# A change to a kernel

A Trainium2 kernel in Tile for eight cores. Each change is traced through the code before it is run; then its result is given, and at the end why.

## The inputs

From the reference program:

~~~python
kernel_name = 'mk_conv_preact_d1_conv_nhwc256_de0d3d'
~~~

The reference program's inputs, by name, type and shape, before any split over the cores:

~~~text
x: bfloat16 [4, 64, 64, 256]
L0_conv_coarse: bfloat16 [4, 32, 32, 256]
L0_conv_attend_w: bfloat16 [256, 256]
L0_conv_select_w: bfloat16 [256, 256]
L0_conv_offset_w: bfloat16 [512, 512]
L0_conv_om_w: bfloat16 [3, 3, 512, 216]
L0_conv_om_b: bfloat16 [216]
L0_conv_dcn_w: bfloat16 [3, 3, 256, 256]
L0_conv_dcn_b: bfloat16 [256]
~~~

## The kernel

This version passes the check below. Parts that the changes do not touch are left out, as marked.

~~~python
from contextlib import ExitStack
import ml_dtypes
import numpy as np
import concourse.bass as bass
import concourse.tile as tile
from concourse import mybir
from concourse.libnrt import (
    PhysicalAddress,
    get_dma_mask_from_physical,
    logical_to_physical_core_id,
)
BF = mybir.dt.bfloat16
F32 = mybir.dt.float32
U16 = mybir.dt.uint16
ALU = mybir.AluOpType
ACTF = mybir.ActivationFunctionType
PSUM = bass.MemoryType.PSUM
SP = mybir.EngineType.SP
POOL = mybir.EngineType.Pool
H = W = 64
C = 256
NG, NK = 8, 9
GK = NG * NK
HALF_ROWS = 32
TROWS, TCOLS = 50, 42
REACH = 8
WROWS = 24
WIN = WROWS * TCOLS
IDX_MAX = 22 * TCOLS + 40
FCOLS = 66
FMAX = 64 * FCOLS + 64
MAGIC = 12582912.0
NBLK = 8
OMS = 216 // 8
UPC = 6 * 64 + 6 * 32
def input_shard_spec():
    b = ("core_a", "core_b")
    return {
        "x": (b, None, None, None),
        "L0_conv_coarse": (b, None, None, None),
        "L0_conv_om_w": (None, None, None, ("core_a", "core_b", "hbm")),
    }
def _consts():
    bf = ml_dtypes.bfloat16
    p = np.arange(128)
    eye = np.eye(128, dtype=np.float32)
    perm = (p[:, None] == ((p % 8) * 16 + p // 8)[None, :]).astype(np.float32)
    mats = np.concatenate([eye, -TCOLS * perm, -perm], axis=1).astype(bf)
    hx = np.zeros((32, 64), np.float32)
    for u in range(64):
        i = u // 2
        o = i - 1 if u % 2 == 0 else i + 1
        hx[i, u] += 0.75
        hx[min(max(o, 0), 31), u] += 0.25
    def up_matrix(shift, lo, hi, first):
        m = np.zeros((4, 32, 6, 64), np.float32)
        n = np.zeros((4, 32, 6, 32), np.float32)
        for j in range(6):
            u = shift + j
            if u < lo or u >= hi:
                continue
            i = u // 2
            o = i - 1 if u % 2 == 0 else i + 1
            if lo == 0:
                o = min(max(o, 0), 31)
            for row, wt in ((i, 0.75), (o, 0.25)):
                m[row - first, :, j, :] += wt * hx
                n[row - first, :, j, :] += wt * np.eye(32, dtype=np.float32)
        return np.concatenate([m.reshape(128, 384), n.reshape(128, 192)], axis=1)
    mid = up_matrix(1 + 2 * 8, -100, 200, 8)
    ups = np.zeros((2, 2, 128, UPC), np.float32)
    ups[0, 0] = up_matrix(-3, 0, 64, 0)
    ups[1, 0] = mid
    ups[0, 1] = mid
    ups[1, 1] = up_matrix(32 + 27, 0, 64, 28)
    ups = np.concatenate([np.stack([mid, mid])[:, None], ups], axis=1)
    ups = ups.transpose(0, 2, 1, 3).reshape(2, 128, 3 * UPC).astype(bf)
    tab = np.zeros((2, 128, 20), np.float32)
    for h in range(2):
        for q in range(8):
# ... lines 81 to 84 left out
        tab[h, :, 11] = 1 - h
        ky = np.minimum(p // 8, 8) // 3 - 1
        for blk in range(8):
            rb, s = blk // 2, blk % 2
            start = 32 * h + 8 * rb + ky - REACH
            colbase = -1 if s == 0 else 23
            tab[h, :, 12 + blk] = IDX_MAX - ((63 - start) * TCOLS + 63 - colbase)
    grp = (p[:, None] // 8 == p[None, :] // 8).astype(np.float32) / (8.0 * H * W)
    kc = np.zeros((1, 216), np.float32)
    for ch in range(144):
        k = (ch // 2) % 9
        kc[0, ch] = (k // 3 - 1) if ch % 2 == 0 else (k % 3 - 1)
    hup = np.zeros((4, 32, 3, 2, 4, 32), np.float32)
    for kx in range(3):
        for sd in range(2):
            for c in range(32):
                u = 32 * sd + c + kx - 1
                if 0 <= u < 64:
                    for r in range(4):
                        hup[r, :, kx, sd, r, c] = hx[:, u]
    pair = np.zeros((8, 128, 8), np.float32)
    for r in range(8):
        pair[r, :, r // 2 * 2 : r // 2 * 2 + 2] = 1.0
    bc = np.zeros((128, 3, 128), np.float32)
    for k3 in range(3):
        for g in range(8):
            bc[(3 * k3 + 2) * 8 + g, k3, g * 16 : g * 16 + 16] = 1.0
    return mats, ups, tab, grp, kc.astype(bf), pair, hup.reshape(128, 768).astype(bf), bc.astype(bf)
def kernel(tc, ins, outs):
    nc = tc.nc
    V, A, P, T, S = nc.vector, nc.scalar, nc.gpsimd, nc.tensor, nc.sync
    x, coarse = ins["x"], ins["L0_conv_coarse"]
    out = outs[0]
    mats_np, ups_np, tab_np, grp_np, kc_np, pair_np, hup_np, bc_np = _consts()
    mats_d = nc.inline_tensor(mats_np, name="c_mats")
    ups_d = nc.inline_tensor(ups_np, name="c_ups")
    tab_d = nc.inline_tensor(tab_np, name="c_tab")
    grp_d = nc.inline_tensor(grp_np, name="c_grp")
    pair_d = nc.inline_tensor(pair_np, name="c_pair")
    hup_d = nc.inline_tensor(hup_np, name="c_hup")
    bc_d = nc.inline_tensor(bc_np, name="c_bc")
    kc_d = nc.inline_tensor(kc_np, name="c_kc")
    group = [list(range(8))]
    recv = nc.dram_tensor("recv", [4, H, W, C], BF, kind="Internal")
    recv_far = nc.dram_tensor("recv_far", [4, H, W, C], BF, kind="Internal")
    iscr = [nc.dram_tensor(f"iscr{b}", [GK, 16, 32], U16, kind="Internal") for b in range(NBLK)]
    spid = S.partition_id()
    h = S.snap(spid % 2)
    with ExitStack() as top:
        const = top.enter_context(tc.tile_pool(name="const", bufs=1))
        wk = top.enter_context(tc.tile_pool(name="wk", bufs=1))
        wp3 = top.enter_context(tc.tile_pool(name="wp3", bufs=1))
        psp = top.enter_context(tc.tile_pool(name="psp", bufs=1, space=PSUM))
        mats = const.tile([128, 384], BF, name="mats")
        ident, mrow, mcol = mats[:, 0:128], mats[:, 128:256], mats[:, 256:384]
        tab = const.tile([128, 20], F32, name="tab")
        brow = const.tile([128, 216], BF, name="brow")
        ones = const.tile([128, 128], BF, name="ones")
        dcnb = const.tile([128, 2], BF, name="dcnb")
        sel = const.tile([128, 2, C], BF, name="sel")
        tabs = [
            const.tile([128, TROWS, TCOLS, 2], BF, name="tabL"),
            const.tile([128, TROWS, TCOLS, 2], BF, name="tabR"),
        ]
        Wf = const.tile([128, 2, 8, 2 * 9 * OMS], BF, name="Wf")
        Wd = const.tile([128, 9, 2, C], BF, name="Wd")
        xs = const.tile([128, 3, 2, 2, 34, 32], BF, name="xs")
        cv = const.tile([128, 2, 34, 32], BF, name="cv")
        zs = const.tile([128, 8, 8, 3, OMS], BF, name="zs")
        hup = const.tile([128, 3, 2, 128], BF, name="hup")
        fcx = const.tile([128, 16, C], BF, name="fcx")
        small = const.tile([128, 64], F32, name="small")
        bcast = const.tile([128, 3, 128], BF, name="bcast")
        reach = const.tile([128, 2 * NBLK], F32, name="reach")
        reachs = const.tile([128, 8, 1], F32, name="reachs")
        reach1 = const.tile([128, 1], F32, name="reach1")
        far = const.tile([128, 1], BF, name="far")
        farn = const.tile([128, 1], mybir.dt.int32, name="farn")
        def bank(name="ps"):
            return psp.tile([128, 512], F32, name=name, tag="ps", bufs=3)
        def dpbank():
            return psp.tile([128, 512], F32, name="z", tag="dp", bufs=2)
        def zhalf(q, half, z, eng=A):
            n = 0
            for c in range(2):
                for ky in range(3):
# ... lines 171 to 179 left out
                    n += 1
            (A.copy if eng is A else V.tensor_copy)(zs[:, q, 4 * half : 4 * half + 4].rearrange("p r k m -> p (r k m)"), z[:, 0 : 12 * OMS])
        def zquad(q):
            for half in range(2):
                zhalf(q, half, bank("z"))
        def conv_tile(b, t, om):
            rb, s = b // 2, b % 2
            o = om[:, t, 0:216]
            T.matmul(o, ones[:], brow[:], start=True, stop=False)
            for kx in range(3):
                T.matmul(o, hup[:, kx, s, :], zs[:, 2 * rb + t, :, kx, :], start=False, stop=False)
            for kt in range(2):
                for k in range(9):
                    r = 8 * rb + 4 * t + k // 3
                    l = xs[:, k % 3, kt, s, r : r + 4, :].rearrange("p r c -> p (r c)")
                    w0 = (kt * 9 + k) * OMS
                    T.matmul(o, l, Wf[:, 0, :, w0 : w0 + OMS], start=False, stop=kt == 1 and k == 8)
        def new_om():
            return psp.tile([128, 2, 256], F32, name="om", tag="om", bufs=2)
        class Prep:
            def __init__(self, b, om, whole=None):
                self.b, self.om, self.whole = b, om, whole
            def farthest(self):
                for i in range(2):
                    past = wk.tile([128, 2, 144], BF, name="past")
                    A.activation(
                        past[:],
                        self.om[:, :, 0:144],
                        ACTF.Relu,
                        bias=small[:, 40:41],
                        scale=1.0 - 2 * i,
                        accum_out=reach[:, 2 * self.b + i : 2 * self.b + i + 1],
                    )
            def coords_u(self, t):
                b, om = self.b, self.om
                rb, s = b // 2, b % 2
                if t == 0:
                    self.u = wk.tile([128, 2, GK, 2], F32, name="u")
                uv = self.u[:].rearrange("p t (k g) y -> p t k g y", g=NG)
                q = om[:, t, 0:144].rearrange("p (g k y) -> p k g y", k=NK, y=2)
                A.activation(uv[:, t, :, :, 0], q[:, :, :, 0], ACTF.Relu, bias=tab[:, 2 * rb + t : 2 * rb + t + 1])
                A.activation(uv[:, t, :, :, 1], q[:, :, :, 1], ACTF.Relu, bias=tab[:, 8 + s : 9 + s])
            def coords_v(self):
                self.v = wk.tile([128, 2, GK, 2], F32, name="v")
                A.activation(self.v[:], self.u[:], ACTF.Relu, bias=small[:, 32:33], scale=-1.0)
                self.m = wk.tile([128, 2, GK], BF, name="m")
                A.activation(
                    self.m[:].rearrange("p t (k g) -> p t k g", g=NG),
                    self.om[:, :, 144:216].rearrange("p t (g k) -> p t k g", k=NK),
                    ACTF.Sigmoid,
                )
            def coords(self):
                self.coords_u(0)
                self.coords_u(1)
                self.coords_v()
            def round(self):
                r = wk.tile([128, 2, GK, 2], F32, name="r")
                V.tensor_scalar(r[:], self.v[:], -0.5, MAGIC, ALU.add, ALU.add)
                self.nn = wk.tile([128, 2, 2, GK], BF, name="nn")
                A.activation(
                    self.nn[:].rearrange("p t y e -> p t e y"), r[:], ACTF.Identity, bias=small[:, 33:34]
                )
            def index(self):
                b, nn, row = self.b, self.nn, mrow
                origin, top = tab[0:GK, 12 + b : 13 + b], 35
                if self.whole is not None:
                    row, origin, top = self.whole, small[0:GK, 39:40], 37
                ip = bank("ip")
                for t in range(2):
                    o = ip[0:GK, 0:256].rearrange("p (l h) -> p l h", h=16)[:, :, 8 * t : 8 * t + 8]
                    T.matmul(o, nn[:, t, 0], row, start=True, stop=False)
                    T.matmul(o, nn[:, t, 1], mcol, start=False, stop=True)
                sidx = wk.tile([GK, 16, 16], F32, name="sidx")
                A.activation(
                    sidx[:],
                    ip[0:GK, 0:256].rearrange("p (l h) -> p l h", h=16),
                    ACTF.Relu,
                    bias=origin,
                    scale=-1.0,
                )
                self.ixt = wk.tile([GK, 16, 2, 16], U16, name="ixt")
                for y in range(2):
                    A.activation(
                        self.ixt[:, :, y], sidx[:], ACTF.Relu, bias=small[0:GK, top + y : top + y + 1], scale=-1.0
                    )
            def index_store(self, q=S):
                q.dma_start(out=iscr[self.b][:], in_=self.ixt[:].rearrange("e l y i -> e l (y i)"))
            def index_direct(self, n):
                self.ix = wk.tile([128, NK, 32], U16, name="ix", bufs=2)
                for k in range(n):
                    S.dma_start(
                        out=self.ix[:, k, :], in_=self.ixt[NG * k : NG * k + NG].rearrange("g l y i -> g l (y i)")
                    )
            def index_load(self, lo=0):
                if lo == 0:
                    self.ix = wk.tile([128, NK, 32], U16, name="ix", bufs=2)
                S.dma_start(
                    out=self.ix[:, lo:], in_=iscr[self.b][NG * lo :].rearrange("(k g) l i -> (g l) k i", g=NG)
                )
            def frac(self):
                self.fr = wk.tile([128, 2, 2, GK], BF, name="fr")
                nv = self.nn[:].rearrange("p t y e -> p t e y")
                V.tensor_tensor(self.fr[:].rearrange("p t y e -> p t e y"), self.v[:], nv, ALU.subtract)
            def wy0(self):
                self.wy = wk.tile([128, 2, 2, GK], BF, name="wy")
                V.tensor_tensor(self.wy[:, :, 0], self.m[:], self.fr[:, :, 0], ALU.mult)
            def wy1(self):
                V.tensor_tensor(self.wy[:, :, 1], self.m[:], self.wy[:, :, 0], ALU.subtract)
            def w40(self):
                self.w4 = wk.tile([128, 2, 2, 2, GK], BF, name="w4")
                fx = self.fr[:, :, 1].unsqueeze(2).broadcast_to([128, 2, 2, GK])
                V.tensor_tensor(self.w4[:, :, 0], self.wy[:], fx, ALU.mult)
            def w41(self):
                V.tensor_tensor(self.w4[:, :, 1], self.wy[:], self.w4[:, :, 0], ALU.subtract)
            def weights(self):
                self.frac()
                self.wy0()
                self.wy1()
                self.w40()
                self.w41()
            def weights_t(self, both=False):
                self.wT = wk.tile([GK, 2, 512, 2], BF, name="wT", bufs=2)
                for y in range(2):
                    wp = bank("wp")
                    for xx in range(2):
                        for t in range(2):
                            o = wp[0:GK].rearrange("p (n x) -> p n x", x=2)[:, 128 * t : 128 * t + 128, xx]
                            T.matmul(o, self.w4[:, t, xx, y], ident, start=True, stop=True)
                    (V.tensor_copy if both and y else A.copy)(
                        self.wT[:, y], wp[0:GK].unsqueeze(2).broadcast_to([GK, 512, 2])
                    )
        def load_x(b):
            for t in range(2):
                r = 8 * (b // 2) + 4 * t
                S.dma_start(
                    out=fcx[:, 2 * b + t, :],
                    in_=x[0, bass.ds(h * 32 + r, 4), 32 * (b % 2) : 32 * (b % 2) + 32, :],
                )
        preps = {}
        w3s = {}
        def load_w(j):
            b, k3 = j // 3, j % 3
            if b >= NBLK:
                return
            w3 = w3s[j] = wp3.tile([128, 3, 2048], BF, name="w3", bufs=3)
            wT = preps[b].wT
            for kk in range(2 if j in by_pe else 3):
                k = 3 * k3 + kk
                S.dma_start(
                    out=w3[:, kk],
                    in_=wT[NG * k : NG * k + NG]
                    .rearrange("g y n d -> g (y n d)")
                    .unsqueeze(1)
                    .broadcast_to([NG, 16, 2048]),
                )
        by_pe = (15, 17, 18, 20, 21, 22, 23)
        def expand(j):
            if j not in by_pe:
                return
            for y in range(2):
                wp = bank("wx")
                T.matmul(wp[:], bcast[0:GK, j % 3, :], preps[j // 3].wT[:, y, 0:512, 0], start=True, stop=True)
                A.copy(
                    w3s[j][:, 2, 1024 * y : 1024 * y + 1024].rearrange("p (n d) -> p n d", d=2),
                    wp[:].unsqueeze(2).broadcast_to([128, 512, 2]),
                )
        with ExitStack() as st:
            sp = st.enter_context(tc.tile_pool(name="start", bufs=1))
            attw = sp.tile([128, 2, C], BF, name="attw")
            offx = sp.tile([128, 2, 512], BF, name="offx")
            offc = sp.tile([128, 2, 512], BF, name="offc")
            omw = sp.tile([128, 9, 4 * OMS], BF, name="omw")
            wmine = sp.tile([128, 2, 2 * 9 * OMS], BF, name="wmine")
            selT = sp.tile([128, 2, C], BF, name="selT")
            grp = sp.tile([128, 128], F32, name="grp")
            mfb = sp.tile([128, 2], BF, name="mfb")
            part = sp.tile([128, 4], F32, name="part")
            parts = sp.tile([128, 8, 4], F32, name="parts")
            picked = sp.tile([128, 4, 8], F32, name="picked")
            pair = sp.tile([128, 8], F32, name="pair")
            xo = sp.tile([128, 16, 258], BF, name="xo")
            xh = sp.tile([128, C], BF, name="xh")
            sp.tile([128, 2480], BF, name="pad")
            xT = sp.tile([128, 2, 34, W], BF, name="xT")
            dg = sp.tile([128, 2, 128], F32, name="dg")
            AT = sp.tile([128, 4, 512], BF, name="AT")
            sp.tile([128, 2304], BF, name="pad2")
            cg = sp.tile([128, 3, C], BF, name="cg")
            ups = sp.tile([128, 2, UPC], BF, name="ups")
# ... lines 369 to 375 left out
            V.memset(brow[:], 0.0)
            V.memset(small[:, 32:33], 65.0)
            V.memset(small[:, 33:34], -MAGIC)
            V.memset(small[:, 40:41], 1.0 - REACH)
            V.memset(small[:, 22:24], -0.5)
            V.memset(small[:, 35:36], float(IDX_MAX))
            V.memset(small[:, 36:37], float(IDX_MAX + TCOLS))
            V.memset(xo[:, :, 0:1], 1.0)
            V.memset(xo[:, :, 257:258], 1.0)
# ... lines 385 to 390 left out
            def load_coarse(g):
                mul, off = first_row[g]
                S.dma_start(
                    out=cgs[g],
                    in_=coarse[0, bass.ds(h * mul + off, 4), :, :].rearrange("r w c -> (r w) c"),
                )
            def load_ups(v):
                S.dma_start(
                    out=upm[v],
                    in_=ups_d[bass.ds(h, 1), :, v * UPC : v * UPC + UPC].rearrange("o p n -> (o p) n"),
                )
            S.dma_start(out=sel[:], in_=ins["L0_conv_select_w"].rearrange("(t p) f -> p t f", p=128))
            A.dma_start(out=mats[:], in_=mats_d[:, :])
            S.dma_start(out=offx[:], in_=offw[0:256, :].rearrange("(t p) f -> p t f", p=128))
            A.dma_start(out=omw[:], in_=ins["L0_conv_om_w"].rearrange("a b (p m) f -> p (a b) (m f)", m=4))
# ... lines 406 to 408 left out
            for j in range(2):
                S.dma_start(out=xo[:, 8 * j : 8 * j + 8, 1:257], in_=xown[:, 8 * j : 8 * j + 8, :])
            A.activation(small[:, 34:35], small[:, 32:33], ACTF.Sigmoid)
            load_coarse(1)
            load_ups(1)
# ... lines 414 to 424 left out
            for f in range(2):
                ps = bank()
                for c in range(2):
                    T.matmul(ps[:, c * 128 : c * 128 + 128], sel[:, c, f * 128 : f * 128 + 128], ident, start=True, stop=True)
                V.tensor_copy(selT[:, f, :], ps[:, 0:256])
            for m in range(4):
                ps = bank()
                for f in range(2):
                    T.matmul(ps[:, 0:256], offx[:, f, m:512:4], selT[:, f, :], start=f == 0, stop=f == 1)
                (A.copy if m % 2 else V.tensor_copy)(AT[:, m, 0:256], ps[:, 0:256])
            with tc.collective(replica_groups=group, shared_outs=[Wf[:], parts[:]], sems=3) as wcc:
                for half in range(2):
                    if half == 1:
                        for m in range(4):
                            ps = bank()
                            for c in range(2):
                                T.matmul(
                                    ps[:, c * 128 : c * 128 + 128], offc[:, c, m:512:4], ident, start=True, stop=True
                                )
                            if m % 2:
                                A.mul(AT[:, m, 256:512], ps[:, 0:256], 2.0)
                            else:
                                V.tensor_scalar(AT[:, m, 256:512], ps[:, 0:256], 2.0, None, ALU.mult)
                    for c in range(2):
                        kt = 2 * half + c
                        ps = bank()
                        for m in range(4):
# ... lines 452 to 457 left out
                            )
                        (A.copy if c else V.tensor_copy)(
                            wmine[:, half, c * 9 * OMS : (c + 1) * 9 * OMS], ps[:, 0 : 9 * OMS]
                        )
# ... lines 462 to 464 left out
                def table(g, later=None, tags=("ps", "ps"), eng=V):
                    v = {1: 1, 6: 2}.get(g, 0)
                    nr = 6 if g < 8 else 2
                    r0 = 6 * g
                    msk = tab[:, 10:11] if g == 0 else tab[:, 11:12] if g >= 7 else None
                    for c in range(2):
                        ps = psp.tile([128, 512], F32, name="ps", tag=tags[c], bufs={"ps": 3, "dp": 2, "f": 1}[tags[c]])
                        T.matmul(ps[:, 0 : nr * 64], cgs[g][:, c:C:2], upm[v][:, 0 : nr * 64], start=True, stop=True)
                        psv = ps[:, 0 : nr * 64].rearrange("p (r w) -> p r w", w=W)
                        o = tabs[0][:, r0 : r0 + nr, 1:42, c]
                        i = psv[:, :, 0:41]
                        if msk is None:
                            A.copy(o, i)
                        else:
                            A.mul(o, i, msk)
                        if later is None:
                            right(r0, nr, c, psv, msk, eng)
                        else:
                            later.append((r0, nr, c, psv, msk))
                def right(r0, nr, c, psv, msk, eng=V):
                    o = tabs[1][:, r0 : r0 + nr, 0:41, c]
                    i = psv[:, :, 23:64]
                    if msk is not None:
                        (eng.mul if eng is A else eng.tensor_scalar_mul)(o, i, msk)
                    else:
                        (eng.copy if eng is A else eng.tensor_copy)(o, i)
                def vertical(g, ps=None):
                    v = {1: 1, 6: 2}.get(g, 0)
                    r0 = 6 * g - 8
                    lo = max(-r0, 0)
                    ps = ps or bank()
                    for c in range(2):
                        T.matmul(ps[:, 192 * c : 192 * c + 192], cgs[g][:, c:C:2], upm[v][:, 384:UPC], start=True, stop=True)
                    A.copy(
                        cv[:, :, r0 + lo : r0 + 6, :],
                        ps[:, 0:384].rearrange("p (t r w) -> p t r w", t=2, w=32)[:, :, lo:6, :],
                    )
                gram = [psp.tile([128, 512], F32, name=f"gram{c}", tag="dp", bufs=2) for c in range(2)]
                def stats(t, i, first, last):
                    T.matmul(gram[0][:, 0:129], t[:, i, 1:129], t[:, i, 0:129], start=first, stop=last)
                    T.matmul(gram[1][:, 0:129], t[:, i, 129:257], t[:, i, 129:258], start=first, stop=last)
                ps = bank()
                for c in range(2):
                    T.matmul(ps[:, c * 128 : c * 128 + 128], xh[:, c * 128 : c * 128 + 128], ident, start=True, stop=True)
                for c in range(2):
                    V.tensor_copy(
                        xT[:, c, 0:34:33, :], ps[:, c * 128 : c * 128 + 128].rearrange("p (r w) -> p r w", w=W)
                    )
                for i2 in range(8):
                    ps = bank()
                    for q in range(2):
                        i = 2 * i2 + q
                        stats(xo, i, i == 0, i == 15)
                        for c in range(2):
                            T.matmul(
                                ps[:, c * 256 + q * 128 : c * 256 + q * 128 + 128],
                                xo[:, i, 1 + c * 128 : 129 + c * 128],
                                ident,
                                start=True,
                                stop=True,
                            )
# ... lines 526 to 539 left out
                dg2 = sp.tile([128, 2, 128], F32, name="dg")
# ... lines 541 to 565 left out
            pst = psp.tile([128, 2, C], F32, name="pst", tag="f", bufs=1).rearrange("p t c -> p (t c)")
# ... lines 567 to 628 left out
            t3, t4 = [], []
            table(3, t3, ("dp", "dp"))
            p0.weights()
            p0.weights_t(True)
            load_w(0)
            p0.index_load(3)
# ... lines 635 to 638 left out
            conv_tile(1, 1, om1)
            V.tensor_copy(small[:, 24:26], dcnb[:])
            zhalf(2, 0, dpbank(), V)
            p1.coords()
# ... lines 643 to 651 left out
        with ExitStack() as st:
            gp = st.enter_context(tc.tile_pool(name="gp", bufs=1, reuse_waits="tile"))
            depth = 3
            def gather(b, k3, whole=None):
                rb, s = b // 2, b % 2
                g3 = gp.tile([128, 3, 2048], BF, name="g3", bufs=depth)
                for kk in range(3):
                    k = 3 * k3 + kk
                    if whole is None:
                        r0 = (8 * rb + k // 3) * TCOLS
                        words = tabs[s][:].rearrange("p r c e -> p (r c e)").bitcast(F32)[:, r0 : r0 + WIN]
                    else:
                        words = whole[:].rearrange("p r c e -> p (r c e)").bitcast(F32)
                    P.indirect_copy(
                        g3[:, kk].bitcast(F32).rearrange("p (n e) -> p n e", e=2),
                        words.rearrange("p (n e) -> p n e", e=2),
                        preps[b].ix[:, k, :],
                        True,
                    )
                return g3
            def blend(g3, w3, mode, then=(), tapwise=False):
                then = dict(then)
                s3 = gp.tile([128, 3, 1024], BF, name="s3", bufs=depth)
                def rows(lo, hi, o):
                    V.tensor_tensor(o[:, lo:hi, 0:1024], g3[:, lo:hi, 0:1024], g3[:, lo:hi, 1024:2048], ALU.add)
                for kk in range(3):
                    V.tensor_tensor(g3[:, kk], g3[:, kk], w3[:, kk], ALU.mult)
                    if tapwise:
                        rows(kk, kk + 1, s3)
                    if kk in then:
                        then[kk]()
                if not tapwise:
                    rows(0, 2 if mode == 3 else 3, g3 if mode == 2 else s3)
                if 3 in then:
                    then[3]()
                if mode == 2:
                    gv = g3[:, :, 0:1024].rearrange("p k (n x e) -> p k n x e", x=2, e=2)
                    o = s3[:, :, 0:512].rearrange("p k (n e) -> p k n e", e=2)
                    V.tensor_tensor(o, gv[:, :, :, 0], gv[:, :, :, 1], ALU.add)
                n = {1: 2, 2: 1, 3: 2}[mode]
                src = [(s3[:, kk], n) for kk in range(3)]
                if mode == 3:
                    src[2] = (g3[:, 2], 4)
                return src
            def dcn(dp, src, k3):
                for kk in range(3):
                    tap(dp, src[kk], 3 * k3 + kk)
            def tap(dp, src, k, ts=(0, 1)):
                if isinstance(dp, list):
                    for t in ts:
                        pixels(dp[t], src, k, 128 * t, 128 * t + 128)
                else:
                    pixels(dp, src, k, 0, 256)
            def pixels(dp, src, k, lo, hi):
                s, n = src
                px = s[:, 0 : 512 * n].rearrange("p (y n x e) -> p y n x e", y=max(n // 2, 1), n=256, e=2)
                for e in range(2):
                    for half in range(2):
                        for i in range(n):
                            T.matmul(
                                dp[:, half, 0 : hi - lo],
                                Wd[:, k, e, half * 128 : half * 128 + 128],
                                px[:, i // 2, lo:hi, i % 2, e],
# ... lines 715 to 717 left out
            def relu(dp, n=C, split=0):
                rr = wk.tile([128, 2, C], BF, name="rr", bufs=2)
                if split:
                    V.tensor_scalar(rr[:, 1, 0:n], dp[:, 1, 0:n], small[:, 25:26], 0.0, ALU.add, ALU.max)
                for half in range(2 - split):
                    A.activation(rr[:, half, 0:n], dp[:, half, 0:n], ACTF.Relu, bias=small[:, 24 + half : 25 + half])
                return rr
            def base(b, f, ts=(0, 1)):
                rb, s = b // 2, b % 2
                for i, t in enumerate(ts):
                    r = 8 * rb + 4 * t + 1
                    for c in range(2):
                        l = xs[:, 1, c, s, r : r + 4, :].rearrange("p r c -> p (r c)")
                        T.matmul(f[:, i], l, sel[:, c, :], start=i + c == 0, stop=False)
                    T.matmul(f[:, i], ident, fcx[:, 2 * b + t, :], start=False, stop=False)
                return f
            def finish(b, f, rr, ts=(0, 1)):
                n = len(ts)
                for i in range(n):
                    for half in range(2):
                        T.matmul(
                            f[:, i, half * 128 : half * 128 + 128],
                            rr[:, half, 128 * i : 128 * i + 128],
                            ident,
                            start=False,
                            stop=i + half == n,
                        )
                A.copy(fcx[:, 2 * b + ts[0] : 2 * b + ts[0] + n], f[:, 0:n])
            def rect(dram, bi, h0, b, ts):
                r, s = 32 * h0 + 8 * (b // 2) + 4 * ts[0], b % 2
                return dram[bi, r : r + 4 * len(ts), 32 * s : 32 * s + 32, :].rearrange(
                    "(t r) w c -> r w t c", t=len(ts)
                )
            def rows_of(dram, b, ts):
                r, s = 8 * (b // 2) + 4 * ts[0], b % 2
                return dram[:].rearrange("b (h r) w c -> (b h) r w c", h=2)[
                    1:8, r : r + 4 * len(ts), 32 * s : 32 * s + 32, :
                ]
            def send(cc, j, blocks, late=(), recv=recv, ts=(0, 1)):
# ... lines 757 to 783 left out
                for b in blocks:
                    for t in ts:
                        r = 8 * (b // 2) + 4 * t
                        S.dma_start(out=out[0, r : r + 4, 32 * (b % 2) : 32 * (b % 2) + 32, :], in_=fcx[:, 2 * b + t, :])
            sends = {b: ([b - 1], [b - 2] if b > 1 else []) for b in range(1, 7)}
            sends[7] = ([6], [5, 6])
            engines = {mybir.EngineType.PE, mybir.EngineType.DVE, SP, mybir.EngineType.Activation, POOL}
            with tc.collective(replica_groups=group, shared_outs=[recv[:], reachs[:]], sems=10) as cc:
                with tc.manual_schedule(engines=engines):
# ... lines 793 to 795 left out
                    for b in range(NBLK):
                        dp = psp.tile([128, 2, C], F32, name="dp", tag="dp", bufs=2)
                        if b == NBLK - 1:
                            dp = [dp, psp.tile([128, 2, C], F32, name="dp", tag="dp", bufs=2)]
# ... lines 800 to 811 left out
                        if b == 0:
                            s3 = blend(g3, w3s[0], 1, {1: p1.weights}, True)
                            p1.weights_t()
                        else:
                            s3 = blend(g3, w3s[3 * b], mode[0], {0: prv.w41} if prv else {})
                        if b + 1 < NBLK:
                            load_x(b + 1)
                        if last:
                            finish(*last)
                        if prv:
                            prv.weights_t()
                        load_w(3 * b + 3)
                        if b == 0:
                            rest = gp.tile([128, 3, 1024], BF, name="s3", bufs=3).rearrange("p a b -> p (a b)")
                            S.dma_start(out=bcast[:], in_=bc_d[:, :, :])
                            for g in range(5, 9):
                                cgs[g] = rest[:, (g - 5) * C : (g - 4) * C]
                                load_coarse(g)
                            for n, v in enumerate((0, 2)):
                                upm[v] = rest[:, 1024 + n * UPC : 1024 + n * UPC + UPC]
                                load_ups(v)
                        dcn(dp, s3, 0)
                        if b == NBLK - 1:
                            expand(3 * b + 2)
                            fs = [psp.tile([128, 2, C], F32, name="f", tag="f", bufs=1), new_om()]
                            for t in range(2):
                                base(b, fs[t], (t,))
                        g3 = gather(b, 1)
                        s3 = blend(g3, w3s[3 * b + 1], mode[1], {3: nxt.round} if nxt and b else {}, b == NBLK - 1)
                        if b == 0:
                            nxt.round()
                        if b + 4 < 8:
                            zquad(b + 4)
                        if b == 0:
                            dcn(dp, s3, 1)
                        if nxt:
                            nxt.index()
                            nxt.index_store()
                        load_w(3 * b + 4)
                        if nxt:
                            nxt.index_load()
                        if b:
                            dcn(dp, s3, 1)
                        if b == 0:
                            p1.farthest()
                        if nxt:
                            nxt.farthest()
                        if b < 3:
                            table(5 + b, eng=A)
                        if b < 2:
                            vertical(5 + b)
                        if b == 2:
                            table(8, eng=A)
                        expand(3 * b + 3)
                        if b + 3 < NBLK:
                            om = new_om()
                            conv_tile(b + 3, 0, om)
                        if b < NBLK - 1:
                            f = base(b, psp.tile([128, 2, C], F32, name="f", tag="f", bufs=1))
                        g3 = gather(b, 2)
                        if b in sends:
                            send(cc, nsent, *sends[b])
                            nsent += 1
                        if b == 6:
                            V.tensor_reduce(reach1[:], reach[:], axis=mybir.AxisListType.X, op=ALU.max)
                            cc.remote_dma_broadcast_einops(
                                reachs[:], reach1[:], remote_sem=cc.sems[9], repeat="R p f -> S p R f"
                            )
                        if b == NBLK - 1:
                            break
                        prep = {0: nxt.frac, 1: nxt.wy0, 2: nxt.wy1, 3: nxt.w40} if nxt else {}
                        s3 = blend(g3, w3s[3 * b + 2], mode[2], prep)
                        load_w(3 * b + 5)
                        dcn(dp, s3, 2)
                        last = (b, f, relu(dp))
                        expand(3 * b + 4)
                        if b < NBLK - 2:
                            expand(3 * b + 5)
                    w3 = w3s[23]
                    s3 = gp.tile([128, 3, 1024], BF, name="s3", bufs=depth)
                    for kk in range(2):
                        V.tensor_tensor(g3[:, kk], g3[:, kk], w3[:, kk], ALU.mult)
                        V.tensor_tensor(s3[:, kk], g3[:, kk, 0:1024], g3[:, kk, 1024:2048], ALU.add)
                        tap(dp, (s3[:, kk], 2), 6 + kk)
                    for t in range(2):
                        gv = g3[:, 2].rearrange("p (y n) -> p y n", y=2)[:, :, 512 * t : 512 * t + 512]
                        wv = w3[:, 2].rearrange("p (y n) -> p y n", y=2)[:, :, 512 * t : 512 * t + 512]
                        V.tensor_tensor(gv, gv, wv, ALU.mult)
                        V.tensor_tensor(s3[:, 2, 512 * t : 512 * t + 512], gv[:, 0], gv[:, 1], ALU.add)
                    for t in range(2):
                        tap(dp, (s3[:, 2], 2), 8, (t,))
                        finish(b, fs[t], relu(dp[t], 128, t), (t,))
                        send(cc, nsent + t, [b], [b], ts=(t,))
                    cc.wait_inc(cc.sems[9], 16, acquire=[reachs[:]])
                    V.tensor_reduce(reach1[:], reachs[:].rearrange("p r o -> p (r o)"), axis=mybir.AxisListType.X, op=ALU.max)
                    V.tensor_scalar(far[:], reach1[:], 0.0, None, ALU.is_gt)
                    ps = bank()
                    T.matmul(ps[:, 0:1], ones[:], far[:], start=True, stop=True)
                    A.copy(farn[:], ps[:, 0:1])
        with ExitStack() as st:
            gp = st.enter_context(tc.tile_pool(name="far", bufs=1))
            depth = 1
            anyfar = nc.values_load(farn[0:1, 0:1], min_val=0, max_val=128)
            with tc.If(anyfar > 0):
                rowf = gp.tile([128, 128], BF, name="rowf")
                tabw = gp.tile([128, FCOLS, FCOLS, 2], BF, name="tabw")
                cgw = gp.tile([128, 12, C], BF, name="cgw")
                upw = gp.tile([128, 3, 384], BF, name="upw")
                V.tensor_scalar(rowf[:], mrow, FCOLS / TCOLS, None, ALU.mult)
                V.memset(small[:, 39:40], 0.0)
                V.memset(small[:, 37:38], float(FMAX))
                V.memset(small[:, 38:39], float(FMAX + FCOLS))
                V.memset(tabw[:, :, 0:66:65, :], 0.0)
                for v, hh in ((0, 0), (1, 0), (2, 1)):
                    S.dma_start(out=upw[:, v], in_=ups_d[hh, :, v * UPC : v * UPC + 384])
                firsts = [0] + list(range(1, 29, 3)) + [28]
                for g, f0 in enumerate(firsts):
# ... lines 929 to 931 left out
                    for c in range(2):
                        ps = bank()
                        T.matmul(ps[:, 0:384], cgw[:, g, c:C:2], upw[:, v], start=True, stop=True)
                        V.tensor_copy(
                            tabw[:, r0 : r0 + j1 - j0, 1:65, c],
                            ps[:, 64 * j0 : 64 * j1].rearrange("p (r w) -> p r w", w=W),
                        )
                for b in range(NBLK):
# ... lines 940 to 951 left out
                    f = base(b, psp.tile([128, 2, C], F32, name="f", tag="f", bufs=1))
                    dp = psp.tile([128, 2, C], F32, name="dp", tag="dp", bufs=2)
                    for k3 in range(3):
                        load_w(3 * b + k3)
                        dcn(dp, blend(gather(b, k3, tabw), w3s[3 * b + k3], 1), k3)
                    finish(b, f, relu(dp))
                with tc.collective(replica_groups=group, shared_outs=[recv_far[:]], sems=1) as cc:
                    send(cc, 0, list(range(NBLK)), list(range(NBLK)), recv_far)
~~~

## The check

Each version is built for the chip and then run in the instruction-level simulator with its race detector on. The run must end, and the outputs must be finite and agree with the reference within bounds. A version can fail by a data race, a semaphore race, a deadlock, NaN or inf, wrong values, a read of memory that it has not written, or a refusal by the build. The simulator fills memory that was never written with NaN and refuses most reads of bytes that still belong to an earlier tile. Tile gives a tile its slot at its first write; tiles of one tag take their slots in the order in which the code first writes them, while other ready work may be reordered; a deadlock over slots is found when the kernel is built.

## Change 1, to the kernel above

~~~diff
--- before.py
+++ after.py
@@ -45,7 +45,7 @@
     p = np.arange(128)
     eye = np.eye(128, dtype=np.float32)
     perm = (p[:, None] == ((p % 8) * 16 + p // 8)[None, :]).astype(np.float32)
-    mats = np.concatenate([eye, -TCOLS * perm, -perm], axis=1).astype(bf)
+    mats = np.concatenate([eye, -TCOLS * perm, -perm, -eye], axis=1).astype(bf)
     hx = np.zeros((32, 64), np.float32)
     for u in range(64):
         i = u // 2
@@ -135,8 +135,8 @@
         wk = top.enter_context(tc.tile_pool(name="wk", bufs=1))
         wp3 = top.enter_context(tc.tile_pool(name="wp3", bufs=1))
         psp = top.enter_context(tc.tile_pool(name="psp", bufs=1, space=PSUM))
-        mats = const.tile([128, 384], BF, name="mats")
-        ident, mrow, mcol = mats[:, 0:128], mats[:, 128:256], mats[:, 256:384]
+        mats = const.tile([128, 512], BF, name="mats")
+        ident, mrow, mcol, nident = [mats[:, 128 * i : 128 * i + 128] for i in range(4)]
         tab = const.tile([128, 20], F32, name="tab")
         brow = const.tile([128, 216], BF, name="brow")
         ones = const.tile([128, 128], BF, name="ones")
@@ -233,7 +233,7 @@
                 self.coords_u(1)
                 self.coords_v()
             def round(self):
-                r = wk.tile([128, 2, GK, 2], F32, name="r")
+                r = self.r = wk.tile([128, 2, GK, 2], F32, name="r", bufs=2)
                 V.tensor_scalar(r[:], self.v[:], -0.5, MAGIC, ALU.add, ALU.add)
                 self.nn = wk.tile([128, 2, 2, GK], BF, name="nn")
                 A.activation(
@@ -278,19 +278,20 @@
                 )
             def frac(self):
                 self.fr = wk.tile([128, 2, 2, GK], BF, name="fr")
-                nv = self.nn[:].rearrange("p t y e -> p t e y")
-                V.tensor_tensor(self.fr[:].rearrange("p t y e -> p t e y"), self.v[:], nv, ALU.subtract)
+                V.scalar_tensor_tensor(
+                    self.fr[:].rearrange("p t y e -> p t e y"), self.r[:], -MAGIC, self.v[:], ALU.add, ALU.subtract
+                )
             def wy0(self):
                 self.wy = wk.tile([128, 2, 2, GK], BF, name="wy")
                 V.tensor_tensor(self.wy[:, :, 0], self.m[:], self.fr[:, :, 0], ALU.mult)
             def wy1(self):
-                V.tensor_tensor(self.wy[:, :, 1], self.m[:], self.wy[:, :, 0], ALU.subtract)
+                V.tensor_tensor(self.wy[:, :, 1], self.m[:], self.wy[:, :, 0], ALU.add)
             def w40(self):
                 self.w4 = wk.tile([128, 2, 2, 2, GK], BF, name="w4")
                 fx = self.fr[:, :, 1].unsqueeze(2).broadcast_to([128, 2, 2, GK])
                 V.tensor_tensor(self.w4[:, :, 0], self.wy[:], fx, ALU.mult)
             def w41(self):
-                V.tensor_tensor(self.w4[:, :, 1], self.wy[:], self.w4[:, :, 0], ALU.subtract)
+                V.tensor_tensor(self.w4[:, :, 1], self.wy[:], self.w4[:, :, 0], ALU.add)
             def weights(self):
                 self.frac()
                 self.wy0()
@@ -304,7 +305,7 @@
                     for xx in range(2):
                         for t in range(2):
                             o = wp[0:GK].rearrange("p (n x) -> p n x", x=2)[:, 128 * t : 128 * t + 128, xx]
-                            T.matmul(o, self.w4[:, t, xx, y], ident, start=True, stop=True)
+                            T.matmul(o, self.w4[:, t, xx, y], nident if xx != y else ident, start=True, stop=True)
                     (V.tensor_copy if both and y else A.copy)(
                         self.wT[:, y], wp[0:GK].unsqueeze(2).broadcast_to([GK, 512, 2])
                     )
@@ -842,16 +843,13 @@
                             nxt.round()
                         if b + 4 < 8:
                             zquad(b + 4)
-                        if b == 0:
-                            dcn(dp, s3, 1)
+                        dcn(dp, s3, 1)
                         if nxt:
                             nxt.index()
                             nxt.index_store()
                         load_w(3 * b + 4)
                         if nxt:
                             nxt.index_load()
-                        if b:
-                            dcn(dp, s3, 1)
                         if b == 0:
                             p1.farthest()
                         if nxt:
~~~

### Trace

1. The diff, in order.
 - `_consts`: `mats` gains a fourth 128-column block `-eye`; the array goes from [128, 384] to [128, 512] bf16.
 - `mats` tile: 512 columns, and `nident` names columns 384 to 511.
 - `round`: tag `r` gets `bufs=2` and is kept as `self.r`.
 - `frac`: one `V.scalar_tensor_tensor` on `self.r` and `self.v` replaces the subtraction of `nn`.
 - `wy1`, `w41`: subtract becomes add.
 - `weights_t`: `nident` is used where `xx != y`.
 - Main loop: `dcn(dp, s3, 1)` for b > 0 moves ahead of `nxt.index()`, `index_store`, `load_w(3b+4)` and `index_load`.

2. Who writes `nident`? `A.dma_start(out=mats[:], in_=mats_d[:, :])` moves the whole array, and `mats_d` is an inline tensor of the new array, so both sides are [128, 512]. The list comprehension gives columns 0, 128, 256 and 384 for i = 0..3. The first three keep their old meaning (eye, -TCOLS*perm, -perm), the fourth is -eye. Values -1 and 0 are exact in bf16. The first reader is `p0.weights_t(True)`, through the same tile, so the dependency on the load is tracked. Closed by that DMA.

3. Does the sign of `fr` stay consistent? `r` = v - 0.5 + MAGIC, so r - MAGIC is the rounded integer n.
 - Old `nn` was the same n in bf16; v is at most 65, so n is exact there. Old fr = v - n.
 - New: (r + (-MAGIC)) - v = n - v = -f, with f the old value. r sits near 2^23 + 2^22, so r - MAGIC is exact in fp32. Rounding to bf16 is symmetric, so the result is exactly the negative.
 - `wy[:, :, 0]` = m * (-f_y) = -a, where a was the old value.
 - `wy[:, :, 1]` = m + (-a) = m - a, as before.

4. Do the four corners come out positive? `w4` is indexed [p, t, xx, y, e], and `w4[:, :, 0]` takes the whole `wy` times -f_x.
 - xx=0, y=0: (-a)(-f_x), positive.
 - xx=0, y=1: (m - a)(-f_x), negative.
 - xx=1, y=0: -a + a f_x = -a(1 - f_x), negative.
 - xx=1, y=1: (m - a) - (m - a)f_x, positive.
 The negative ones are exactly xx != y, where `weights_t` multiplies by `nident`. The matmul computes w4.T @ (-eye), one term per output, so the flip is exact. `wT` therefore holds the old values. Operands of that matmul are bf16 [128, 72] and [128, 128]; the output step of 2 is unchanged.

5. Is the new Vector instruction legal? Its inputs are `r` and `v`, both fp32 in SBUF, both starting at partition 0, so there is no pair of different start quadrants. The output is bf16 in SBUF, with the same permuted view that the old `tensor_tensor` wrote. The scalar is an immediate, which the Trainium skill gives as fp32, and -12582912.0 is exact in fp32.
 The question that remains is the pattern rank. The inputs are contiguous 288-element runs, but the output view p t e y has free steps 144, 1 and 72, which do not merge, so it needs three free dims. The Trainium skill says that the `tensor_tensor` layout holds three 3-D patterns and no immediate. It does not say how many dims the layout with an immediate holds. A refusal over rank is possible, and no printed line decides it.

6. Can the lifetime of `r` deadlock or expose stale data? Before, `r` was dead after the `nn` activation; now it lives until `frac`.
 - In the prologue `p0.weights()` comes before `p1.coords()`. p1's `r` takes the other slot.
 - b=0: `p1.weights` runs in the first blend, then `nxt.round()` for block 2 takes p0's slot, whose `frac` reader has already been issued. `nxt.frac` is in the third blend.
 - b=1, a middle trip: `nxt.round` for block 3 runs at key 3 of the second blend and takes p1's slot; `frac` of block 2 was in trip 0.
 - b=5: `nxt` for block 7 follows the same order.
 There is never more than one block waiting between `round` and `frac` in the loop, so two slots suffice. `v` still has one slot with the same last reader, `frac`. `nn` loses a reader, which only releases it sooner. The far-path calls are among lines 940 to 951, left out.

7. Does the space hold? In bytes per partition, with small tiles padded to 32.
 - `const` before: mats 768, tab 96, brow 448, ones 256, dcnb 32, sel 1024, tabs 16800, Wf 15552, Wd 9216, xs 26112, cv 4352, zs 10368, hup 1536, fcx 8192, small 256, bcast 768, the five last tiles 192. Sum 95968.
 - `wk` before: past 576, u 1152, v 1152, m 288, r 1152, nn 576, sidx 1024, ixt 1024, ix 1152, fr 576, wy 576, w4 1152, wT 8192, rr 2048. Sum 20640.
 - `wp3`: 3 * 12288 = 36864. `gp`: 3 * 12288 + 3 * 6144 = 55296.
 The total was 208768. Growth is 256 for `mats` and 1152 for `r`, which gives 210176 against about 212,800, so about 2,600 remain. The `start` pool's printed tiles come to about 46.9 KB, below `gp`, and the `far` pool to about 44.6 KB. Both pools shift by the same amount as `gp`, so the relative places set by `pad` and `pad2` stay. The printed tiles fit.

8. Can the moved `dcn` wait on something issued later? On PE it now sits before the `index` matmuls. Its inputs are `s3` (and `g3[:, 2]` in mode 3), `Wd` and `dp`.
 - The blend that writes `s3` needs `g3` from `gather(b, 1)` and `w3s[3b+1]`, loaded in the previous trip. For j = 22 at b = 7, `expand(22)` was issued as `expand(3 * b + 4)` at b = 6, before this.
 - The blend's hook `nxt.round` puts a Vector op and an ACT op in order; the Vector adds after it do not read `nn`.
 - None of these needs `nxt.index`, `ixt`, `iscr` or `load_w(3b+4)`, so no cycle forms.
 - Behind it, `index` starts later, then the store and the load; these still follow in order.
 - `load_w(3b+4)` reuses the slot of `w3s[3b+1]`, whose reader is the blend, not the `dcn`.

9. Are PSUM groups disturbed? `dp` uses tag `dp`, `index` uses tag `ps`; live tiles hold distinct banks. The tap order on `dp` is still k3 = 0, 1, 2, so the accumulation flags see the same order; the body of `pixels` is partly left out but is keyed on k. `zquad(b+4)` stays ahead of the `dcn` for b < 4, and trip 0 is unchanged. For b = 7 `nxt` is absent and `dp` is a list; the call keeps the same arguments. No semaphore of `cc` moves.

10. Weighing. Signs, slots, order and space all close on printed lines. The riskiest new access is `frac` reading `self.r` long after `round`; it closes with `bufs=2` and `frac` of one block being issued before `round` of the next. The one open matter is the three-dim output of `scalar_tensor_tensor` with an immediate, which could only show as a build refusal and which no printed line establishes. The forecast is a pass, with H as the remaining risk.

Verdict before the run: it passes the check (chance of passing: 72 in 100).

### Result

The version was refused by the build.

~~~text
AssertionError: scalar_tensor_tensor: out lowers to [[288, 128], [144, 2], [1, 72], [72, 2]], which has 3 free dimensions of more than one element; the compiler back end takes at most two besides the partition dimension (contiguous dimensions merge: slice or rearrange the operand so that they do, or issue one scalar_tensor_tensor per outer index) (the compiler back end: "ScalarTensorTensor instruction requires 2D or 3D inputs")
~~~

## Trying a fix

Step 5 of the trace found this open point: the message's [144, 2], [1, 72], [72, 2] are the three free steps it lists for `frac`, and the limit is two. One `scalar_tensor_tensor` per `t` drops [144, 2], keeping the fused operation; no other printed line issues one.

~~~diff
--- before.py
+++ after.py
@@ -279,7 +279,8 @@
             def frac(self):
                 self.fr = wk.tile([128, 2, 2, GK], BF, name="fr")
-                V.scalar_tensor_tensor(
-                    self.fr[:].rearrange("p t y e -> p t e y"), self.r[:], -MAGIC, self.v[:], ALU.add, ALU.subtract
-                )
+                for t in range(2):
+                    V.scalar_tensor_tensor(
+                        self.fr[:, t].rearrange("p y e -> p e y"), self.r[:, t], -MAGIC, self.v[:, t], ALU.add, ALU.subtract
+                    )
             def wy0(self):
                 self.wy = wk.tile([128, 2, 2, GK], BF, name="wy")
~~~

Each output becomes [1, 72], [72, 2] behind the partition dimension, and each input is a contiguous run of 144, so the rank limit holds. The two calls write disjoint halves of the same tile and add no tile or byte. The refusal came at build time, so the lifetime of `r`, the space and the moved `dcn` have not yet been tested; the left-out far path is the main remaining risk. A pass is likely. Chance of passing: 85 in 100.

The patched version passed the check.

The run confirms that one `scalar_tensor_tensor` per `t` is accepted, and that the longer-lived `r` and the moved `dcn` passed together with it; none was tested alone, and the patched version was not run on a chip. The patch cures the fault. It gives up only the single instruction in `frac`, which becomes two on disjoint halves. The far path named as a risk rests partly on left-out lines; the pass does not show whether its arm ran.

## Why change 1 failed

The rule comes from the message: `scalar_tensor_tensor` takes at most two free dimensions of more than one element, counted after merging. Two neighbours merge only if the outer step equals the inner step times the inner count, and here neither pair does. Before the change, `frac` wrote this view with `V.tensor_tensor`, an instruction that was accepted with it.

On a chip. The build refuses this version, so no program exists and nothing reaches a chip.

The trace in hindsight. Step 5 reached the right place and then let it go. It worked out that the view "needs three free dims" and wrote that a refusal over rank was possible. It also recalled that the old `tensor_tensor` had written the same view, which says nothing about a different instruction. Step 10 then ranked the point as unestablished and forecast a pass. The Trainium skill gives the `tensor_tensor` layout three 3-D patterns and no immediate, so `scalar_tensor_tensor` with `-MAGIC` must use another layout, and the old acceptance did not carry over. The limit of two itself comes from the message. Step 10 also called the read of `self.r` the riskiest new access, while the refusal was over the output of that instruction, and it said that the slots close on printed lines although step 6 had found the far-path calls among lines left out.

Step 7 has a small slip: each table of 50 * 42 * 2 * 2 = 8400 bytes pads to 8416, so `const` was 96000 before the change, the new total is 210208 and the spare about 2,600. Its verdict on space stands, and the patched version, which adds no tile, passed.

To carry over. For any `scalar_tensor_tensor`, merge each operand's free dimensions by hand and count those of more than one element: more than two is refused, even on a view that `tensor_tensor` accepted.
